# A change to a kernel

A Trainium2 kernel in raw Bass. Each change is traced through the code before it is run; then its result is given, and at the end why.

## The inputs

From the reference program:

~~~python
kernel_name = 'mk_hybrid_d2_jaxref_r8_2f08df'
~~~

The reference program's inputs, by name, type and shape:

~~~text
L0_attn_a_hidden_states: float32 [1, 1024, 256]
L0_attn_a_Wq: float32 [256, 256]
L0_attn_a_bq: float32 [256]
L0_attn_a_Wk: float32 [256, 256]
L0_attn_a_bk: float32 [256]
L0_attn_a_Wv: float32 [256, 256]
L0_attn_a_bv: float32 [256]
L0_attn_a_Wo: float32 [256, 256]
L0_attn_a_bo: float32 [256]
L0_attn_a_truth_gate: float32 [1]
L0_attn_a_balance_gate: float32 [1]
L0_attn_a_order_gate: float32 [1]
L0_attn_a_justice_gate: float32 [1]
L0_attn_a_harmony_gate: float32 [1]
L0_attn_b_Wq: float32 [256, 192]
L0_attn_b_Wk: float32 [256, 192]
L0_attn_b_Wv: float32 [256, 384]
L0_attn_b_Wa: float32 [256, 6]
L0_attn_b_Wb: float32 [256, 6]
L0_attn_b_Wg: float32 [256, 384]
L0_attn_b_Wo: float32 [384, 256]
L0_attn_b_conv_wq: float32 [192, 4]
L0_attn_b_conv_wk: float32 [192, 4]
L0_attn_b_conv_wv: float32 [384, 4]
L0_attn_b_A_log: float32 [6]
L0_attn_b_dt_bias: float32 [6]
L0_attn_b_norm_weight: float32 [64]
L0_ffn_W_up: float32 [1024, 256]
L0_ffn_W_gate: float32 [1024, 256]
L0_ffn_W_down: float32 [256, 1024]
L1_attn_a_key: float32 [2, 256, 256]
L1_attn_a_value: float32 [2, 256, 256]
L1_attn_a_Wqkv: float32 [768, 256]
L1_attn_a_Wproj: float32 [256, 256]
L1_attn_a_bproj: float32 [256]
L1_attn_b_Wqd: float32 [256, 64]
L1_attn_b_Wqu: float32 [64, 256]
L1_attn_b_Wqr: float32 [64, 1024]
L1_attn_b_Wkvd: float32 [256, 64]
L1_attn_b_Wku: float32 [64, 256]
L1_attn_b_Wvu: float32 [64, 256]
L1_attn_b_Wkr: float32 [256, 64]
L1_attn_b_Wo: float32 [256, 256]
L1_ffn_gate_w: float32 [8, 256]
L1_ffn_w_up: float32 [704, 256]
L1_ffn_w_gate: float32 [704, 256]
L1_ffn_w_down: float32 [256, 704]
L1_ffn_up_A: float32 [8, 16, 256]
L1_ffn_up_B: float32 [8, 704, 16]
L1_ffn_gate_A: float32 [8, 16, 256]
L1_ffn_gate_B: float32 [8, 704, 16]
L1_ffn_down_A: float32 [8, 16, 704]
L1_ffn_down_B: float32 [8, 256, 16]
~~~

## The kernel

This version passes the check below. Parts that the changes do not touch are left out, as marked.

~~~python
from contextlib import ExitStack
import numpy as np
import concourse.bass as bass
from concourse import mybir
F32 = mybir.dt.float32
BF16 = mybir.dt.bfloat16
U32 = mybir.dt.uint32
ALU = mybir.AluOpType
ACT = mybir.ActivationFunctionType
AX = mybir.AxisListType
P = 128
S = 1024
D = 256
NT = S // P
KT = D // P
HALF = 512
NH2 = S // HALF
# ... lines 18 to 21 left out
class Core:
    def __init__(self, nc, ctx):
        self.nc, self.ctx, self.n, self.sems = nc, ctx, 0, []
        self.X = self.sb("x_tokens", [P, NT, D], F32)
        self.XNT = self.sb("xn_features", [P, KT, S], F32)
# ... lines 27 to 37 left out
        self.psum = self.ps("psum", [P, 8, HALF], F32)
# ... lines 39 to 52 left out
        self.retired += self.sems
        self.sems, self.next_sems = self.next_sems, []
    def clear_retired(self):
        self.nc.clear_and_free_semaphores(self.retired)
        self.retired = []
# ... lines 58 to 68 stand in the diff
        self.xn_act, self.xn_dve, self.turned, self.taken = (
            sem(n) for n in ("xn_by_act", "xn_by_dve", "transposed", "taken"))
        self.taken_last = sem("second_features_of_last_taken") if split else None
    def stats(self, dve, t):
        dve.bn_stats(self.core.stats[:, t, :], self.core.X[:, t, :]).then_inc(self.summed, 1)
# ... lines 74 to 77 left out
    def inverse(self, dve, p):
        core, two, t = self.core, slice(2 * p, 2 * p + 2), 2 * p + 1
        dve.wait_ge(self.std_done, p + 1)
        dve.reciprocal(core.rstd[:, two], core.std[:, two]).then_inc(self.rstd_done, 1)
# ... lines 82 to 84 left out
        if p not in self.odd_by_act:
            dve.tensor_scalar(self.xn[:, t, :], core.X[:, t, :], core.mv[:, t, 0:1], core.rstd[:, t:t + 1],
                              ALU.subtract, ALU.mult).then_inc(self.xn_dve, 1)
# ... lines 88 to 112 left out
        core = self.core
# ... lines 114 to 120 left out
    def act(self, act):
        core = self.core
        def take(p):
# ... lines 124 to 128 left out
            act.activation(core.XNT[:, :, 2 * p * P:(2 * p + 2) * P],
                           core.psum[:, self.bank + p, :].rearrange("p (f n) -> p f n", f=KT), ACT.Copy).then_inc(self.taken, 1)
# ... lines 131 to 151 left out
    def pe(self, pe, p):
# ... lines 153 to 156 left out
        split = self.split and p == self.PAIRS - 1
# ... lines 158 to 167 left out
    def keep_busy(self, pe, bank, n, tiles=2):
# ... lines 169 to 171 left out
    def pe_behind(self, pe, t):
        behind = t - self.behind - 1
        if behind >= 0 and behind % 2 == 0:
            self.pe(pe, behind // 2)
        if t == NT - 1:
            for p in range(behind // 2 + 1, self.PAIRS):
# ... lines 178 to 183 left out
                elif p == self.PAIRS - 1:
                    self.keep_busy(pe, self.bank + p, self.awaited)
# ... lines 186 to 189 left out
def load_inputs(nc, core, x_dram, loads, gates, first):
    X, ident = core.X, core.ident
    zeroed, made = core.sem("ident_zeroed"), core.sem("consts_made")
    x_loaded = [core.sem(f"x_loaded_{p}") for p in range(Norm.PAIRS)]
    with ExitStack() as tmp:
        norm = Norm(core, "in", tmp, split=False)
        spare = core.sb("spare_root", [P, 1], F32, tmp)
        with nc.Block() as block:
# ... lines 198 to 220 left out
            def _(pe):
# ... lines 222 to 224 left out
                for p in range(Norm.PAIRS):
                    norm.pe(pe, p)
                    if p == 2:
                        pe.wait_ge(norm.taken, 2)
# ... lines 229 to 244 left out
class Ternary:
    HEADS_EACH, FROM = HEADS // 3, 1
    def __init__(self, core, sources, scope):
        self.core, self.sources = core, sources
# ... lines 249 to 253 left out
        core, n = self.core, KT * DE // SLICES
# ... lines 255 to 259 left out
        self.half = core.sb("half_scales", [P, 2], F32, scope)
        self.loaded = [core.sem(f"ternary_w{i}_loaded") for i in range(3)]
# ... lines 262 to 281 left out
    def pool(self, pool):
        steps = [0]
        def link(instruction):
            steps[0] += 1
            instruction.then_inc(self.total, 1)
            pool.wait_ge(self.total, steps[0])
        for i, signs in enumerate((self.ups, self.gates, self.downs)):
# ... lines 289 to 297 left out
            for j in range(SLICES):
# ... lines 299 to 306 left out
                pool.tensor_tensor(flat[:, j, :], self.high[:, j % 2, :], self.side[:, j % 2, :],
                                   ALU.subtract).then_inc(self.signed, 1)
def ternary_ffn(nc, core, tag, weights, loads, early=None):
    scale, ups, gates, downs = weights.scale, weights.ups, weights.gates, weights.downs
    X, XNT, psum = core.X, core.XNT, core.psum
# ... lines 312 to 316 left out
    with ExitStack() as tmp:
# ... lines 318 to 323 left out
        norm = Norm(core, tag, tmp, early=early)
        cols = lambda half: slice(half * HALF, (half + 1) * HALF)
        units = [(e, half) for half in range(NH2) for e in range(NE)]
        with nc.Block() as block:
# ... lines 328 to 375 left out
            def _(act):
                for half in range(NH2):
                    act.activation(XP[:, 0, 0, cols(half)], XNT[:, 0, cols(half)], ACT.Copy).then_inc(x_high, 1)
# ... lines 379 to 398 left out
            def _(dve):
                for half in range(NH2):
                    dve.tensor_copy(XP[:, 0, 1, cols(half)], XNT[:, 1, cols(half)]).then_inc(x_high_last, 1)
                    for k in range(KT):
                        dve.wait_ge((x_high, x_high_last)[k], half + 1)
                        dve.tensor_tensor(xr[:, k, cols(half)], XNT[:, k, cols(half)], XP[:, 0, k, cols(half)],
                                          ALU.subtract).then_inc(x_rest, 1)
                    for k in range(KT):
                        dve.wait_ge(x_mid, half * KT + k + 1)
                        dve.tensor_tensor(XP[:, 2, k, cols(half)], xr[:, k, cols(half)], XP[:, 1, k, cols(half)],
                                          ALU.subtract).then_inc(x_low, 1)
                for u in range(len(units) + 2):
# ... lines 411 to 418 left out
                    if 1 <= u <= len(units):
# ... lines 420 to 423 left out
                        dve.tensor_tensor(hr[:, (u - 1) % 2, :], h32[:, (u - 1) % 2, :], HP[:, 0, e, cols(half)],
                                          ALU.subtract).then_inc(h_rest, 1)
                    if u >= 2:
                        e, half = units[u - 2]
                        dve.wait_ge(h_mid, u - 1)
                        dve.tensor_tensor(HP[:, 2, e, cols(half)], hr[:, u % 2, :], HP[:, 1, e, cols(half)],
                                          ALU.subtract).then_inc(h_low, 1)
# ... lines 431 to 440 left out
def attention_heads(nc, core, tag, causal, V, O, q_max, k_max, keys, queries, shift_row, exp_kw,
                    shift_dt, out, mask=None, head_loads=None, prep=None, rope=None, aside=None):
    psum, ident = core.psum, core.ident
# ... lines 444 to 477 left out
    with ExitStack() as tmp:
# ... lines 479 to 494 left out
        with nc.Block() as block:
# ... lines 496 to 616 left out
            def _(dve):
# ... lines 618 to 637 left out
                def turned(h):
# ... lines 639 to 641 left out
                    if h >= 2:
                        t4 = o[:, 0:D].rearrange("p (b g d) -> p b g d", b=2, g=4)
                        dve.reciprocal(rc[:, h % 2, :, :], t4[:, :, :, HD]).then_inc(r_done, 1)
# ... lines 645 to 719 left out
                out.act(act, out_bank)
class HeadsOut:
    def __init__(self, core, tag, O, wo, OT, xn, bias=None, x_ready=None, wo_ready=None, next_loads=None, early=None):
        self.core, self.O, self.wo, self.OT, self.bias = core, O, wo, OT, bias
        self.x_ready, self.wo_ready, self.next_loads = x_ready, wo_ready, next_loads
# ... lines 725 to 731 stand in the diff
                                self.O[:, 4 * half + i, f * P:(f + 1) * P], self.core.ident[:])
        last.then_inc(self.turned, 1)
    def product(self, pe, t, k):
        last = pe.matmul(self.core.psum[:, t % 4, 0:D], self.OT[:, k, t * P:(t + 1) * P], self.wo[:, k, :],
                         start=(k == 0), stop=(k == KT - 1))
        if k == KT - 1:
            last.then_inc(self.ready, 1)
    def pe(self, pe, bank):
# ... lines 740 to 742 left out
        self.turn(pe, bank(0), 1, 0)
        self.product(pe, 0, 0)
        pe.wait_ge(self.first_kept_late, 1)
        self.turn(pe, bank(1), 1, 1)
# ... lines 747 to 754 left out
        self.norm.pe_behind(pe, NT - 1)
    def features(self, f, half):
        return self.OT[:, f, half * HALF:(half + 1) * HALF]
    def act(self, act, bank):
        bias = lambda f: 0.0 if self.bias is None else self.bias[:, f:f + 1]
        act.wait_ge(self.turned, 1)
        act.activation(self.features(0, 0), self.core.psum[:, bank(0), :], ACT.Identity, bias=bias(0)).then_inc(self.first_kept, 1)
        for half in range(NH2):
            act.wait_ge(self.turned, NH2 + half + 1)
            act.activation(self.features(1, half), self.core.psum[:, bank(half), :], ACT.Identity,
                           bias=bias(1)).then_inc(self.second_kept, 1)
        self.norm.act(act)
    def dve(self, dve, bank):
        X = self.core.X
        dve.wait_ge(self.turned, 2)
        if self.bias is None:
            dve.tensor_copy(self.features(0, 1), self.core.psum[:, bank(1), :]).then_inc(self.first_kept_late, 1)
# ... lines 772 to 776 left out
        for t in range(NT):
            dve.wait_ge(self.ready, t + 1)
            dve.tensor_tensor(X[:, t, :], self.core.psum[:, t % 4, 0:D], X[:, t, :], ALU.add).then_inc(self.added, 1)
# ... lines 780 to 792 left out
class Gates:
    def __init__(self, core, d):
        self.core, self.d = core, d
# ... lines 796 to 801 left out
        self.loaded, self.rows_in, self.squashed, self.steps, self.all_rows, self.scaled, self.exp_done = (
            core.sem("gates_" + n) for n in ("loaded", "rows_loaded", "exp", "sigmoid", "on_all_rows", "scales", "factor"))
# ... lines 804 to 810 left out
    def sigmoid(self, dve):
# ... lines 812 to 814 left out
        dve.reciprocal(self.two[:], self.two[:]).then_inc(self.steps, 1)
    def spread(self, pe):
        pe.wait_ge(self.steps, 2)
        pe.matmul(self.core.psum[:, 6, 0:2], self.core.ones[:], self.two[:], start=True, stop=True).then_inc(self.all_rows, 1)
# ... lines 819 to 833 left out
def attention16_early(sem, core, tag, wq_d, wk_d):
    wq, wk = (core.arena[:, a:a + KT * D].rearrange("p (k n) -> p k n", k=KT)
              for a in (PARTS_ARENA, PARTS_ARENA + KT * D))
    loaded, ready = sem(f"{tag}_wq_wk_loaded"), sem(f"{tag}_qk_projected")
# ... lines 838 to 846 left out
    def early(pe, half):
# ... lines 848 to 850 left out
def attention16(nc, core, tag, early, wv_d, wo_d, bo_d, gates, next_loads, aside=None, next_early=None):
    X, XNT, psum, ident = core.X, core.XNT, core.psum, core.ident
    sem = lambda n: core.sem(f"{tag}_{n}")
    wq, wk, first_loaded, _, _, project, qk_ready = early
    with ExitStack() as tmp:
# ... lines 856 to 858 left out
        with ExitStack() as tmp2:
# ... lines 860 to 868 left out
            loaded, pads = sem("loaded"), sem("pads_made")
# ... lines 870 to 881 left out
            def loads(sp):
                for w, w_d in ((wv, wv_d), (wo, wo_d)):
                    sp.dma_start(w[:], w_d.rearrange("(k p) n -> p k n", p=P)).then_inc(loaded, 16)
                sp.dma_start(bo[:], bo_d.rearrange("(a n) -> a n", a=1).broadcast_to([P, D])).then_inc(loaded, 16)
            class Prep:
                @staticmethod
                def bank(n, half):
# ... lines 889 to 926 left out
                def act(act, _):
                    copied = lambda n: dict(func=ACT.Copy, scale=scale_of(n)) if gates is None else dict(
                        func=ACT.Identity, bias=bias_of(n))
                    def high_of(n, half):
                        act.wait_ge(qk_ready, NH2 * half + n + 1)
                        act.activation(parts[:, ORDER[n], 0, cols(half)], Prep.bank(n, half), **copied(n)).then_inc(hi, 1)
# ... lines 933 to 935 left out
                    def keep_full(n, half):
                        act.wait_ge(qk_ready, NH2 * n + half + 1)
                        act.activation(full[:, n % 2, cols(half)], Prep.bank(n, half), **copied(n)).then_inc(full_done, 1)
# ... lines 939 to 970 left out
                def dve(dve, _):
                    for half in range(NH2):
                        for n in range(2):
# ... lines 974 to 979 left out
                            dve.scalar_tensor_tensor(rest[:, n, cols(half)], Prep.bank(n, half), by,
                                                     parts[:, ORDER[n], 0, cols(half)], op, ALU.subtract).then_inc(r1, 1)
                            dve.wait_ge(mid, j + 1)
                            dve.tensor_tensor(parts[:, ORDER[n], 2, cols(half)], rest[:, n, cols(half)],
                                              parts[:, ORDER[n], 1, cols(half)], ALU.subtract).then_inc(lo, 1)
                @staticmethod
                def pool(pool):
# ... lines 987 to 992 left out
                    else:
                        pool.wait_ge(gates.exp_done, 1)
                        pool.tensor_copy(V[:, :, :, HD], gates.factor[:].unsqueeze(2).broadcast_to([P, NT, HEADS])).then_inc(pads, 1)
                    pool.wait_ge(pads, 3)
                    pool.wait_ge(lo, FIRST)
                    for n in range(2, 4):
                        pool.wait_ge(hi, FIRST + n - 1)
                        pool.tensor_tensor(rest[:, n % 2, :], full[:, n % 2, :], parts[:, ORDER[n], 0, :],
                                           ALU.subtract).then_inc(r1, 1)
                        pool.wait_ge(mid, FIRST + n - 1)
                        pool.tensor_tensor(parts[:, ORDER[n], 2, :], rest[:, n % 2, :], parts[:, ORDER[n], 1, :],
                                           ALU.subtract).then_inc(lo, 1)
                    pool.wait_ge(loaded, 48)
                    for t in range(NT):
                        pool.tensor_tensor(X[:, t, :], X[:, t, :], bo[:], ALU.add).then_inc(bias_in, 1)
# ... lines 1008 to 1051 left out
            out = HeadsOut(core, tag, O, wo, full, rest[:].rearrange("p u n -> p (u n)").rearrange("p (t d) -> p t d", d=D),
                           bias=gates.bv if gates else None, x_ready=bias_in, next_loads=loads_after if next_loads else None,
                           early=next_early)
# ... lines 1055 to 1059 left out
def project_out(nc, core, tag, O, wo, next_loads, tiles=KT, OT=None, xn=None, bias=None):
    X, psum, ident = core.X, core.psum, core.ident
    turned, kept, ready, added = (core.sem(f"{tag}_{n}") for n in ("o_turned", "o_features", "proj", "added"))
    with ExitStack() as tmp:
        OT = core.sb("attended_features", [P, tiles, S], F32, tmp) if OT is None else OT
        norm = Norm(core, tag, tmp, xn, 1, behind=4, lagging=True)
        with nc.Block() as block:
# ... lines 1067 to 1074 left out
            def _(pe):
                for n in range(NH2 * tiles):
                    half, f = n // tiles, n % tiles
                    if n >= 4:
                        pe.wait_ge(kept, n - 3)
# ... lines 1080 to 1083 left out
                for t in range(NT):
                    pe.wait_ge(kept, tiles * (t // 4 + 1))
# ... lines 1086 to 1093 left out
            def _(act):
                for n in range(NH2 * tiles):
                    half, f = n // tiles, n % tiles
                    act.wait_ge(turned, n + 1)
                    act.activation(OT[:, f, half * HALF:(half + 1) * HALF], psum[:, n % 4, :], ACT.Identity,
                                   bias=0.0 if bias is None else bias[:, f:f + 1]).then_inc(kept, 1)
                norm.act(act)
            @block.vector
            def _(dve):
                for t in range(NT):
                    dve.wait_ge(ready, t + 1)
                    dve.tensor_tensor(X[:, t, :], psum[:, 4 + t % 4, 0:D], X[:, t, :], ALU.add).then_inc(added, 1)
# ... lines 1106 to 1109 left out
NF = FW // P
TAPS = 4
# ... lines 1112 to 1118 left out
CB = GH * (S // P) // NBT
# ... lines 1120 to 1122 left out
EA_ARENA = GH * NT * P
def gated_delta_early(core, tag, d):
# ... lines 1125 to 1127 left out
    cw = core.arena[:, EA_ARENA:EA_ARENA + NF * TAPS].rearrange("p (f t) -> p f t", t=TAPS)
    loaded = core.next_sem(tag + "_w_loaded")
    def loads(sp):
# ... lines 1131 to 1133 left out
        sp.dma_start(cw.rearrange("p f t -> p (f t)"), d["conv"]).then_inc(loaded, 16)
    return wqkv, wgab, cw, loaded, loads
def gated_delta(nc, core, tag, d, early):
# ... lines 1137 to 1139 left out
    X, XNT, psum, ident = core.X, core.XNT, core.psum, core.ident
    sem = lambda n: core.sem(f"{tag}_{n}")
    with ExitStack() as tmp:
# ... lines 1143 to 1155 left out
        with ExitStack() as mid_scope:
# ... lines 1157 to 1182 left out
            def turn_rows(dve, n):
                dve.transpose(MA[n].rearrange("p c t -> p (c t)"), AD[n][:].rearrange("p c j -> p (c j)")
                              ).then_inc(t_turned[n], 1)
# ... lines 1186 to 1219 left out
            with ExitStack() as tmp2:
# ... lines 1221 to 1224 left out
                with ExitStack() as tmp3:
                    sb3 = lambda n, shape, dt=F32: core.sb(n, shape, dt, tmp3)
                    wqkv, wgab, cw, loaded, _ = early
                    Y = PT[:].rearrange("p (f a) n -> p f (a n)", f=NF)
                    proj, tapped, conv = sem("proj"), sem("tap"), sem("conv")
                    silu, turned, kept = sem("silu"), sem("turned"), sem("kept")
# ... lines 1231 to 1241 left out
                    with nc.Block() as block:
# ... lines 1243 to 1248 left out
                        def _(pool):
                            pool.affine_select(out=tri[:], in_=core.ones_sq[:], compare_op=ALU.is_ge, fill=0.0,
                                               base=0, pattern=[[1, P]], channel_multiplier=-1).then_inc(tri_made, 1)
# ... lines 1252 to 1352 left out
                with ExitStack() as tmp3:
# ... lines 1354 to 1362 left out
                    with nc.Block() as block:
# ... lines 1364 to 1405 left out
                        def _(dve):
                            n = [0]
                            def link(i):
                                n[0] += 1
                                i.then_inc(ch, 1)
                                dve.wait_ge(ch, n[0])
# ... lines 1412 to 1448 left out
            with ExitStack() as tmp2:
# ... lines 1450 to 1452 left out
                turned, kept = sem("qk_turned"), [sem("qk_kept_even"), sem("qk_kept_odd")]
# ... lines 1454 to 1461 left out
                def of(a, b):
                    h, t = b
                    return a[:, NT * h:NT * (h + 2)].rearrange("p (a t) n -> p a t n", a=2)[:, :, t:t + 2]
# ... lines 1465 to 1565 left out
            TT = core.sb("t_inverse_transposed", [P, GH * NT, P], F32, mid_scope)
            nWT = core.sb("minus_w_features", [P, 2, S], F32, mid_scope)
            with ExitStack() as tmp2:
# ... lines 1569 to 1583 left out
                bank = lambda b, i: psum[:, 2 * (b % BANKS) + i, 0:CB * T32].rearrange("p (c n) -> p c n", n=T32)
# ... lines 1585 to 1588 left out
                BANKS = 3
# ... lines 1590 to 1617 left out
                def join(copy, b, **kw):
                    for q in (0, 2):
                        copy(TT[group(q), blk(b), group(q + 1)], bank(b, 1)[group(q)], **kw).then_inc(joined[b], 1)
                with nc.Block() as block:
# ... lines 1622 to 1755 left out
                    def _(act):
# ... lines 1757 to 1761 left out
                        def keep_x32(b):
                            act.wait_ge(x_in, b + 1)
                            for q in (1, 3):
                                act.activation(X32[group(q), b], bank(b, 0)[group(q)], ACT.Copy).then_inc(x_kept, 1)
# ... lines 1766 to 1769 left out
                        for n in range(2 * NH2):
# ... lines 1771 to 1773 left out
                            act.activation(QET[0:w, f, half * HALF:(half + 1) * HALF], psum[0:w, n, :], ACT.Copy).then_inc(qe_kept, 1)
# ... lines 1775 to 1838 left out
            with ExitStack() as tmp2:
# ... lines 1840 to 1854 left out
                with nc.Block() as block:
# ... lines 1856 to 1895 left out
                    def _(dve):
                        def mean_squares(t):
                            dve.wait_ge(squared, t + 1)
                            dve.reduce_sum(ms[:, t], sq[:, t % 2].rearrange("p (h c) -> p h c", c=GV), AX.X).then_inc(summed, 1)
                            dve.wait_ge(summed, t + 1)
                            dve.tensor_scalar(ms[:, t], ms[:, t], 1.0 / GV, RMS_EPS, ALU.mult, ALU.add).then_inc(ms_done, 1)
                        def norm_and_gate(t):
                            by_head = O[:, t].rearrange("p (h c) -> p h c", c=GV)
                            dve.wait_ge(rooted, t + 1)
                            dve.reciprocal(rr[:, t], ms[:, t]).then_inc(rr_done, 1)
# ... lines 1906 to 1952 left out
            project_out(nc, core, tag, O, wo, None, tiles=3,
                        OT=PT[:].rearrange("p c n -> p (c n)")[:, 0:3 * S].rearrange("p (f n) -> p f n", f=3),
                        xn=TT[:].rearrange("p c n -> p (c n)")[:, 0:NT * D].rearrange("p (t n) -> p t n", t=NT))
NX = 8
RANK = 16
TOPK = 2
# ... lines 1959 to 1962 left out
LAST = [slice(half * (DH % P), (half + 1) * (DH % P)) for half in range(NH2)]
assert 2 * (DH % P) == P
def routed_weights(core, d):
# ... lines 1966 to 1971 left out
    w = {"gate": take(KT, NX), "up": take(KT, DH), "gt": take(KT, DH), "upA": take(KT, P), "gtA": take(KT, P),
         "upB": take(DH), "gtB": take(DH), "down": take(NFT, D), "dnA": take(NFT, P), "dnB": take(D), "expert": take(P)}
    router_loaded, loaded = core.next_sem("router_loaded"), core.next_sem("routed_w_loaded")
    full = (NFT - 1) * P
    def loads(sp):
        sp.dma_start(w["gate"], d["gate"].rearrange("(k p) n -> p k n", p=P)).then_inc(router_loaded, 16)
        sp.dma_start(w["expert"], d["expert"]).then_inc(router_loaded, 16)
        for name in ("upA", "gtA", "up", "gt"):
            sp.dma_start(w[name], d[name].rearrange("(k p) n -> p k n", p=P)).then_inc(loaded, 16)
        for name in ("upB", "gtB", "dnB"):
            sp.dma_start(w[name], d[name]).then_inc(loaded, 16)
        for name in ("down", "dnA"):
            sp.dma_start(w[name][:, 0:NFT - 1, :], d[name][0:full, :].rearrange("(k p) n -> p k n", p=P)
                         ).then_inc(loaded, 16)
# ... lines 1986 to 2003 stand in the diff
    sem = lambda n: core.sem(f"{tag}_{n}")
    with ExitStack() as tmp:
        sb = lambda n, shape, dt=F32: core.sb(n, shape, dt, tmp)
        MASK = sb("expert_mask", [P, TOPK, S])
        CB = sb("weight_rows", [P, TOPK, S])
        H = sb("slot_hidden", [P, TOPK, NFT, S])
        MX = sb("mixed_hidden", [P, NFT, S])
        DL = sb("lora_down", [P, S])
        with ExitStack() as tmp2:
            sb2 = lambda n, shape, dt=F32: core.sb(n, shape, dt, tmp2)
            LG, m8 = sb2("logits", [P, NT, NX]), sb2("sorted", [P, NT, 8])
            ix, ixf = sb2("indices", [P, NT, 8], U32), sb2("indices_f", [P, NT, TOPK])
            pm, gm, ps_, rs = (sb2(n, [P, TOPK]) for n in ("part_max", "all_max", "part_sum", "inv_sum"))
            ev, cw = sb2("exp_top", [P, NT, TOPK]), sb2("weights", [P, NT, TOPK])
            mk = sb2("wide_rows", [P, 2, TOPK, NT, P])
            lg_in, lg_out, top, idx, ch = sem("logits"), sem("logits_kept"), sem("top"), sem("index"), sem("chain")
            pmax, gmax, dif, ex, tot, tot_in = sem("part_max"), sem("all_max"), sem("dif"), sem("exp"), sem("part_sum"), sem("total")
            wide, turned, kept = sem("wide"), sem("turned"), sem("kept")
            tot_read = sem("total_read")
            Z = sb2("lora_in", [P, 2, TOPK, S])
            sil, gc = sb2("silu", [P, 2, HALF]), sb2("gate_weighted", [P, 2, HALF])
            MD = sb2("mask_differences", [P, S])
            d1 = MD
            d_in, d_part, d_done, out_in, added = sem("d_in"), sem("d_part"), sem("d_done"), sem("out_in"), sem("added")
            norm = Norm(core, tag, tmp2, early=next_layer.early) if out_dram is None else None
            D_BANK, OUT_BANK = ((6, 7), (4, 5)), (6, 7, 4, 5)
            z_in, z_done, up_in, silu, gated, hid, mixed = (sem(n) for n in
                ("z_in", "z_done", "up_in", "silu", "gated", "hidden", "mixed"))
# ... lines 2032 to 2037 stand in the diff
                if half is None:
                    return [(LAST[h], slice(FT[f][0], DH), kept_in(h)) for h in range(NH2)]
                return [(slice(0, P), slice(FT[f][0], FT[f][0] + P), kept_in(half))]
            steps = [(0, 0)] + [s for p in range(1, NP) for s in ((p, 0), (p - 1, 1))] + [(NP - 1, 1)]
            at = {s: i for i, s in enumerate(steps)}
            with nc.Block() as block:
                @block.sync
                def _(sp):
                    if next_layer:
                        next_layer.loads(sp)
                    if out_dram is not None:
                        for p in range(NT // 2):
                            sp.wait_ge(added, 2 * p + 2)
                            sp.dma_start(out_dram[2 * p * P:(2 * p + 2) * P, :].rearrange("(t p) d -> p t d", p=P),
                                         X[:, 2 * p:2 * p + 2, :]).then_inc(core.stored, 16)
                        sp.wait_ge(core.stored, 16 * (NT // 2))
# ... lines 2054 to 2064 stand in the diff
                                lora_part(half, j, k)
                    def base_part(p, j):
                        for kk in range(KT):
                            for rows, features, cols in tiles(p):
                                pe.matmul(psum[rows, 2 * (p % BUF) + j, :], w[("up", "gt")[j]][:, kk, features],
                                          XNT[:, kk, cols], start=(kk == 0), stop=False, skip_group_check=True)
                    def base(p):
                        for j in range(2):
                            base_part(p, j)
                    def turn_rows(kind, half):
                        pe.wait_ge(wide, 2 * half + kind + 1)
                        for k in range(TOPK):
                            n = TOPK * (2 * half + kind) + k
                            if n >= 2:
                                pe.wait_ge(kept, n - 1)
                            for j in range(4):
                                last = pe.transpose(psum[:, 4 + n % 2, j * P:(j + 1) * P],
                                                    mk[:, kind, k, 4 * half + j, :], ident[:])
                            last.then_inc(turned, 1)
                    if router_loaded:
# ... lines 2085 to 2108 stand in the diff
                        if (p, k) == (2, 0):
                            pe.wait_ge(kept, 2 * TOPK * NH2)
                        if k == 0 and p >= BUF:
                            pe.wait_ge(silu, at[p - BUF, 1] + 1)
                            pe.wait_ge(gated, at[p - BUF, 1] + 1)
                        if k == 0 and p >= 2:
                            base(p)
                        if f == 0:
                            pe.wait_ge(z_done, 2 * TOPK * half + 2 * (k + 1))
# ... lines 2118 to 2120 left out
                        for j, wl in enumerate(("upB", "gtB")):
                            for rows, features, cols in tiles(p):
                                last = pe.matmul(psum[rows, 2 * (p % BUF) + j, :], w[wl][:, features], Z[:, j, k, cols],
                                                 start=False, stop=True, skip_group_check=True)
                            last.then_inc(up_in, 1)
                    def lora_down(half):
                        for k in range(TOPK):
                            for f in range(NFT - 1):
                                last = pe.matmul(psum[:, D_BANK[half][k], :], w["dnA"][:, f, :],
                                                 H[:, k, f, half * HALF:(half + 1) * HALF],
# ... lines 2131 to 2137 left out
                    for k in range(TOPK):
                        for half in range(NH2):
                            last = pe.matmul(psum[:, D_BANK[half][k], :], w["dnA"][LAST[half], NFT - 1, :],
                                             H[LAST[half], k, NFT - 1, 0:HALF], start=(half == 1), stop=(half == 0),
# ... lines 2142 to 2146 left out
                    for t in range(NT):
                        bank = OUT_BANK[t % 4]
# ... lines 2149 to 2164 left out
                def _(pool):
                    pool.wait_ge(pmax, 1)
                    pool.partition_all_reduce(gm[:], pm[:], P, bass.bass_isa.ReduceOp.max).then_inc(gmax, 1)
# ... lines 2168 to 2174 left out
                def _(act):
                    act.wait_ge(dif, 1)
                    act.activation(ev[:], ev[:], ACT.Exp).then_inc(ex, 1)
                    def keep_rows(half):
                        for kind, o in enumerate((MASK, CB)):
                            for k in range(TOPK):
                                n = TOPK * (2 * half + kind) + k
                                act.wait_ge(turned, n + 1)
                                act.activation(o[:, k, half * HALF:(half + 1) * HALF], psum[:, 4 + n % 2, :],
                                               ACT.Copy).then_inc(kept, 1)
                    keep_rows(0)
                    for i, (p, k) in enumerate(steps):
# ... lines 2187 to 2191 left out
                        act.activation(sil[:, i % 2, :], psum[:, 2 * (p % BUF), :], ACT.Silu).then_inc(silu, 1)
                    if norm:
                        norm.act(act)
                @block.vector
                def _(dve):
                    c = [0]
                    def link(i):
# ... lines 2199 to 2220 stand in the diff
                                if kind:
                                    last = dve.tensor_scalar(mk[:, 1, k, t, :], core.ones_sq[:], cw[:, t, k:k + 1], None, ALU.mult)
                                else:
# ... lines 2224 to 2246 stand in the diff
                    for i, (p, k) in enumerate(steps):
                        half, f = pairs[p]
                        dve.wait_ge(up_in, 2 * i + 2)
                        for rows, _, cols in tiles(p):
                            last = dve.tensor_tensor(gc[rows, i % 2, :], psum[rows, 2 * (p % BUF) + 1, :], CB[rows, k, cols],
# ... lines 2252 to 2257 left out
                        if i == 1:
                            lora_masked(1)
                            dve.wait_ge(kept, 2 * TOPK * NH2)
                    if next_layer:
                        next_layer.rotate_weights(dve)
                    for half in range(NH2):
                        cols = slice(half * HALF, (half + 1) * HALF)
                        for k, o in enumerate((DL, d1)):
                            dve.wait_ge(d_in, 2 * half + k + 1)
                            dve.tensor_tensor(o[:, cols], psum[:, D_BANK[half][k], :], MASK[:, k, cols],
# ... lines 2268 to 2270 left out
                    for t in range(NT):
                        dve.wait_ge(out_in, t + 1)
                        dve.tensor_tensor(X[:, t, :], psum[:, OUT_BANK[t % 4], 0:D], X[:, t, :], ALU.add).then_inc(added, 1)
                        if norm:
                            dve.wait_ge(added, t + 1)
                            norm.dve(dve, t)
# ... lines 2277 to 2282 left out
class LatentEarly:
    def __init__(self, core, tag, d, scope):
        self.core, self.d = core, d
# ... lines 2286 to 2289 left out
        self.loaded, self.l_in = core.next_sem(tag + "_first_loaded"), core.next_sem(tag + "_l_in")
# ... lines 2291 to 2311 left out
    def early(self, pe, half):
        pe.wait_ge(self.loaded, 96)
        self.latents(pe, half)
def latent_attention(nc, core, tag, d, early, next_loads, next_early):
    X, XNT, psum, ident = core.X, core.XNT, core.psum, core.ident
# ... lines 2317 to 2319 left out
    with ExitStack() as tmp:
# ... lines 2321 to 2323 left out
        with ExitStack() as tmpA:
# ... lines 2325 to 2336 left out
            loaded, masks_made, pads = sem("loaded"), sem("masks_made"), sem("pads_made")
# ... lines 2338 to 2619 left out
            out = HeadsOut(core, tag, O, wo, qT, kT[:].rearrange("p f n -> p (f n)").rearrange("p (t d) -> p t d", d=D),
                           wo_ready=wo_loaded, early=next_early)
# ... lines 2622 to 2627 left out
def build(nc, a, out):
    with ExitStack() as ctx:
        core = Core(nc, ctx)
        of = lambda prefix: {k[2:]: a[k] for k in a if k.startswith(prefix)}
# ... lines 2632 to 2638 left out
        delta = gated_delta_early(core, "gd", of("g_"))
        ternary_ffn(nc, core, "f0", ternary, delta[-1])
        core.layer_done()
        gated_delta(nc, core, "gd", of("g_"), delta)
        core.layer_done()
        early = attention16_early(core.next_sem, core, "ac", a["c_wq"], a["c_wk"])
        ternary_ffn(nc, core, "f1", ternary, early[3], early[4])
        ternary_scope.close()
# ... lines 2647 to 2659 stand in the diff
    c = np.ascontiguousarray
    i = {k: np.asarray(v) for k, v in inputs.items()}
    a = {
        "x": c(i["L0_attn_a_hidden_states"][0]),
        "a_wq": c(i["L0_attn_a_Wq"].T), "a_wk": c(i["L0_attn_a_Wk"].T), "a_wv": c(i["L0_attn_a_Wv"].T),
# ... lines 2665 to 2716 left out
~~~

## The check

Each version is built for the chip and then run in the instruction-level simulator with its race detector on. The run must end, and the outputs must be finite and agree with the reference within bounds. A version can fail by a data race, a semaphore race, a deadlock, NaN or inf, wrong values, a read of memory that it has not written, or a refusal by the build. The simulator fills memory that was never written with NaN and refuses most reads of bytes that still belong to an earlier tile.

## Change 1, to the kernel above

~~~diff
--- before.py
+++ after.py
@@ -58,11 +58,11 @@
 class Norm:
     PAIRS = NT // 2
     def __init__(self, core, tag, scope, room=None, awaited=2, early=None, behind=3, bank=0,
-                 lagging=False, fill=(0, 0), afterwards=None, split=True):
+                 lagging=False, fill=(0, 0), afterwards=None, split=True, odd_by_act=0):
         self.core, sem, self.awaited, self.early, self.behind = core, lambda n: core.sem(f"{tag}_next_{n}"), awaited, early, behind
         self.bank, self.lagging, self.fill, self.afterwards, self.split = bank, lagging, fill, afterwards, split
         self.other = 0 if lagging else 1
-        self.odd_by_act = range(2 if lagging else 0)
+        self.odd_by_act = range(odd_by_act)
         self.xn = core.sb("xn", [P, NT, D], F32, scope) if room is None else room
         self.summed, self.mv_done, self.std_done, self.rstd_done, self.shift_done = (
             sem(n) for n in ("summed", "mean_var", "std", "rstd", "shift"))
@@ -725,7 +725,8 @@
         self.turned, self.first_kept, self.first_kept_late, self.second_kept, self.ready, self.added = (
             core.sem(f"{tag}_{n}") for n in ("o_turned", "first_features_kept", "first_features_kept_late",
                                              "second_features_kept", "proj", "added"))
-        self.norm = Norm(core, tag, None, xn, 1, behind=NT - 1, bank=4, lagging=True, fill=(2, 3), afterwards=early)
+        self.norm = Norm(core, tag, None, xn, 1, behind=NT - 1, bank=4, lagging=True, fill=(2, 3), afterwards=early,
+                         odd_by_act=2)
     def turn(self, pe, bank, f, half):
         for i in range(4):
             last = pe.transpose(self.core.psum[:, bank, i * P:(i + 1) * P],
@@ -1986,18 +1987,20 @@
             for half in range(NH2):
                 sp.dma_start(w[name][LAST[half], NFT - 1, :], d[name][full:DH, :]).then_inc(loaded, 16)
     return w, loads, router_loaded, loaded, 16 * (4 + 3 + 2 * 3)
-LOGITS_BANK = 1
+LOGITS_BANK = (1, 6)
 def logits_of(pe, core, w, t):
     for k in range(KT):
-        last = pe.matmul(core.psum[:, LOGITS_BANK, t * NX:(t + 1) * NX], core.XNT[:, k, t * P:(t + 1) * P],
+        last = pe.matmul(core.psum[:, LOGITS_BANK[t // 4], t * NX:(t + 1) * NX], core.XNT[:, k, t * P:(t + 1) * P],
                          w["gate"][:, k, :], start=(k == 0), stop=(k == KT - 1))
     return last
-def routed_early(core, w, router_loaded):
+EARLY_LORA_BANK = 2
+def lora_early(core, w, loaded=None, all_loaded=None):
     def early(pe, half):
-        if router_loaded:
-            pe.wait_ge(router_loaded, 32)
-        for t in range(4 * half, 4 * half + 4):
-            logits_of(pe, core, w, t)
+        if loaded:
+            pe.wait_ge(loaded, all_loaded)
+        for k in range(KT):
+            pe.matmul(core.psum[:, EARLY_LORA_BANK, :], w["upA"][:, k, :], core.XNT[:, k, half * HALF:(half + 1) * HALF],
+                      start=(k == 0), stop=(k == KT - 1))
     return early
 def routed_ffn(nc, core, tag, w, router_loaded, loaded, all_loaded, next_layer, out_dram=None):
     X, XNT, psum, ident = core.X, core.XNT, core.psum, core.ident
@@ -2032,6 +2035,7 @@
             mask_diff = sem("mask_difference")
             pairs = [(half, f) for half in range(NH2) for f in range(NFT - 1)] + [(None, NFT - 1)]
             NP, BUF = len(pairs), 3
+            LORA_BANK = ((EARLY_LORA_BANK, 2 * BUF + 1), (2 * BUF, 2 * BUF + 1))
             kept_in = lambda half: slice(0, HALF) if half is None else slice(half * HALF, (half + 1) * HALF)
             def tiles(p):
                 half, f = pairs[p]
@@ -2054,11 +2058,12 @@
                 @block.tensor
                 def _(pe):
                     def lora_part(half, j, k):
-                        last = pe.matmul(psum[:, 2 * BUF + j, :], w[("upA", "gtA")[j]][:, k, :],
+                        last = pe.matmul(psum[:, LORA_BANK[half][j], :], w[("upA", "gtA")[j]][:, k, :],
                                          XNT[:, k, half * HALF:(half + 1) * HALF], start=(k == 0), stop=(k == KT - 1))
                         if k == KT - 1:
                             last.then_inc(z_in, 1)
                     def lora_in(half):
+                        pe.wait_ge(lg_out, NH2)
                         for j in range(2):
                             pe.wait_ge(z_done, TOPK + 1 + j)
                             for k in range(KT):
@@ -2085,24 +2090,25 @@
                         pe.wait_ge(router_loaded, 32)
                     if loaded:
                         pe.wait_ge(loaded, all_loaded)
-                    lora_part(0, 0, 0)
-                    for t in range(4, NT):
-                        last = logits_of(pe, core, w, t)
-                    last.then_inc(lg_in, 1)
-                    for n in range(1, 2 * KT):
-                        lora_part(0, n // KT, n % KT)
+                    for half in range(NH2):
+                        for t in range(4 * half, 4 * half + 4):
+                            last = logits_of(pe, core, w, t)
+                        last.then_inc(lg_in, 1)
+                        lora_part(0, 1, half)
+                    base_part(0, 0)
+                    turn_rows(0, 0)
                     pe.wait_ge(tot, 1)
                     pe.matmul(psum[:, 3, 0:TOPK], core.ones_sq[:], ps_[:], start=True, stop=True).then_inc(tot_in, 1)
-                    base_part(0, 0)
-                    turn_rows(0, 0)
                     pe.wait_ge(lg_out, 1)
                     base_part(0, 1)
-                    turn_rows(1, 0)
                     for p, k in steps:
                         half, f = pairs[p]
                         if (p, k) == (1, 0):
+                            pe.wait_ge(z_done, 2 * TOPK - 1)
+                            base_part(1, 0)
+                            turn_rows(1, 0)
                             pe.wait_ge(tot_read, 1)
-                            base(1)
+                            base_part(1, 1)
                             turn_rows(0, 1)
                             turn_rows(1, 1)
                             lora_in(1)
@@ -2199,22 +2205,21 @@
                         c[0] += 1
                         i.then_inc(ch, 1)
                         dve.wait_ge(ch, c[0])
-                    dve.wait_ge(lg_in, 1)
-                    dve.tensor_copy(LG[:].rearrange("p t n -> p (t n)"), psum[:, LOGITS_BANK, 0:NT * NX]).then_inc(lg_out, 1)
-                    dve.wait_ge(lg_out, 1)
-                    for t in range(NT):
-                        dve.max(m8[:, t, :], LG[:, t, :]).then_inc(top, 1)
-                    dve.wait_ge(top, NT)
-                    dve.reduce_max(pm[:], m8[:, :, 0:TOPK].rearrange("p t k -> p k t"), AX.X).then_inc(pmax, 1)
-                    for t in range(NT):
-                        dve.max_index(ix[:, t, :], m8[:, t, :], LG[:, t, :]).then_inc(idx, 1)
-                    dve.wait_ge(idx, NT)
-                    dve.wait_ge(gmax, 1)
-                    dve.tensor_tensor(ev[:], m8[:, :, 0:TOPK], gm[:].unsqueeze(1).broadcast_to([P, NT, TOPK]),
-                                      ALU.subtract).then_inc(dif, 1)
-                    link(dve.tensor_copy(ixf[:], ix[:, :, 0:TOPK]))
-                    dve.wait_ge(ex, 1)
-                    dve.reduce_sum(ps_[:], ev[:].rearrange("p t k -> p k t"), AX.X).then_inc(tot, 1)
+                    def top_two(half):
+                        tiles_of = slice(4 * half, 4 * half + 4)
+                        dve.wait_ge(lg_in, half + 1)
+                        dve.tensor_copy(LG[:, tiles_of, :].rearrange("p t n -> p (t n)"),
+                                        psum[:, LOGITS_BANK[half], 4 * half * NX:4 * (half + 1) * NX]).then_inc(lg_out, 1)
+                        dve.wait_ge(lg_out, half + 1)
+                        for t in range(4 * half, 4 * half + 4):
+                            dve.max(m8[:, t, :], LG[:, t, :]).then_inc(top, 1)
+                        dve.wait_ge(top, 4 * (half + 1))
+                        if half:
+                            dve.reduce_max(pm[:], m8[:, :, 0:TOPK].rearrange("p t k -> p k t"), AX.X).then_inc(pmax, 1)
+                        for t in range(4 * half, 4 * half + 4):
+                            dve.max_index(ix[:, t, :], m8[:, t, :], LG[:, t, :]).then_inc(idx, 1)
+                        dve.wait_ge(idx, 4 * (half + 1))
+                        link(dve.tensor_copy(ixf[:, tiles_of, :], ix[:, tiles_of, 0:TOPK]))
                     def spread(kind, half):
                         for k in range(TOPK):
                             for t in range(4 * half, 4 * half + 4):
@@ -2224,23 +2229,34 @@
                                     last = dve.tensor_scalar(mk[:, 0, k, t, :], w["expert"], ixf[:, t, k:k + 1], ALPHA,
                                                              ALU.is_equal, ALU.mult)
                         last.then_inc(wide, 1)
+                    top_two(0)
                     spread(0, 0)
-                    dve.wait_ge(tot_in, 1)
-                    dve.reciprocal(rs[:], psum[:, 3, 0:TOPK]).then_inc(tot_read, 1)
-                    dve.wait_ge(tot_read, 1)
-                    link(dve.tensor_tensor(cw[:], ev[:], rs[:].unsqueeze(1).broadcast_to([P, NT, TOPK]), ALU.mult))
-                    spread(1, 0)
+                    top_two(1)
+                    dve.wait_ge(gmax, 1)
+                    dve.tensor_tensor(ev[:], m8[:, :, 0:TOPK], gm[:].unsqueeze(1).broadcast_to([P, NT, TOPK]),
+                                      ALU.subtract).then_inc(dif, 1)
+                    dve.wait_ge(ex, 1)
+                    dve.reduce_sum(ps_[:], ev[:].rearrange("p t k -> p k t"), AX.X).then_inc(tot, 1)
+                    def weigh():
+                        dve.wait_ge(tot_in, 1)
+                        dve.reciprocal(rs[:], psum[:, 3, 0:TOPK]).then_inc(tot_read, 1)
+                        dve.wait_ge(tot_read, 1)
+                        link(dve.tensor_tensor(cw[:], ev[:], rs[:].unsqueeze(1).broadcast_to([P, NT, TOPK]), ALU.mult))
                     def lora_masked(half):
                         cols = slice(half * HALF, (half + 1) * HALF)
-                        dve.wait_ge(kept, 2 * TOPK * half + TOPK)
-                        dve.tensor_tensor(MD[:, cols], MASK[:, 1, cols], MASK[:, 0, cols], ALU.subtract).then_inc(mask_diff, 1)
-                        dve.wait_ge(mask_diff, half + 1)
                         for k, m in enumerate((MASK[:, 0, cols], MD[:, cols])):
+                            dve.wait_ge(kept, 2 * TOPK * half + k + 1)
+                            if k:
+                                dve.tensor_tensor(m, MASK[:, 1, cols], MASK[:, 0, cols], ALU.subtract).then_inc(mask_diff, 1)
+                                dve.wait_ge(mask_diff, half + 1)
                             for j in range(2):
-                                dve.wait_ge(z_in, 2 * half + j + 1)
-                                dve.tensor_tensor(Z[:, j, k, cols], psum[:, 2 * BUF + j, :], m, ALU.mult
+                                if half or j:
+                                    dve.wait_ge(z_in, 2 * half + j)
+                                dve.tensor_tensor(Z[:, j, k, cols], psum[:, LORA_BANK[half][j], :], m, ALU.mult
                                                   ).then_inc(z_done, 1)
                     lora_masked(0)
+                    weigh()
+                    spread(1, 0)
                     for kind in range(2):
                         spread(kind, 1)
                     dve.wait_ge(kept, 2 * TOPK)
@@ -2647,13 +2663,13 @@
         core.layer_done()
         routed, routed_loads, *routed_sems = routed_weights(core, of("r_"))
         attention16(nc, core, "ac", early, a["c_wv"], a["c_wo"], a["c_bo"], None, routed_loads,
-                    next_early=routed_early(core, routed, routed_sems[0]))
+                    next_early=lora_early(core, routed, *routed_sems[1:]))
         core.layer_done()
         with ExitStack() as latent_scope:
             early = LatentEarly(core, "la", of("m_"), latent_scope)
             routed_ffn(nc, core, "r0", routed, *routed_sems, early)
             core.layer_done()
-            latent_attention(nc, core, "la", of("m_"), early, None, routed_early(core, routed, None))
+            latent_attention(nc, core, "la", of("m_"), early, None, lora_early(core, routed))
         core.layer_done()
         routed_ffn(nc, core, "r1", routed, None, None, 0, None, out)
 def lay_out(inputs):
~~~

### Trace

1. The hunks in order.
- `Norm`: `odd_by_act` becomes a parameter, default 0. `HeadsOut` passes 2 as before; the lagging norm of `project_out` goes from `range(2)` to `range(0)`.
- `LOGITS_BANK = (1, 6)`: tiles 0..3 to bank 1, tiles 4..7 to bank 6.
- `lora_early` replaces `routed_early`: the previous layer computes `upA` for half 0 into bank 2.
- `LORA_BANK = ((2, 7), (6, 7))`; `lora_part` uses it; `lora_in` gains `wait_ge(lg_out, NH2)`.
- PE start: all logits inside the layer, `lg_in` counts to 2, `lora_part(0, 0, ·)` is gone, the `tot` matmul moves behind `turn_rows(0, 0)`, `turn_rows(1, 0)` moves into step (1, 0).
- DVE: `top_two(half)`, `weigh`, reworked waits in `lora_masked`.
- `build`: `lora_early` gets `loaded` and `all_loaded`.

2. `project_out` norm. `inverse` tests `if p not in self.odd_by_act`, so DVE now normalises the odd tile of all four pairs and increments `xn_dve` four times. The matching waits in `pe` and `act` are left out (lines 131 to 167). The printed test keys on `odd_by_act`, not on `lagging`.

3. Early matmul into bank 2. `early(pe, half)` writes the whole bank whatever `half` is, so a call with half 1 would overwrite half 0. The call site is left out. The old layer code computed only `range(4, NT)` itself, so tiles 0..3 came from the hook, which fits one call with half 0. In `HeadsOut`, `product` uses banks `t % 4`; bank 2 is last read by the DVE add of t = 6. The hook reads `XNT` of half 0, which the norm's ACT work copies out of PSUM from the transposes of `pe_behind(pe, NT - 1)`. The old hook wrote bank 1, last read at t = 5. Whether the hook stands behind `added` for t = 6 lies in left-out lines; this stays open. `fill=(2, 3)` may name counts or banks; its use is left out too. The weights are covered by `wait_ge(loaded, all_loaded)`, 208 = 13 transfers of 16: 4 + 3 + 2 × (1 + 2).

4. Logits. Half 0 writes bank 1 columns 0:32, half 1 writes bank 6 columns 32:64. `top_two` reads `4 * half * NX:4 * (half + 1) * NX`, the same ranges, after `lg_in` ≥ half + 1. Each tile is a group of two consecutive matmuls, start then accumulate, so later starts clear bits of finished groups only. While DVE copies bank 1, PE writes banks 7, 6, 7 and 0: no shared bank. Bank 1 is next written by `base_part(0, 1)`, behind `wait_ge(lg_out, 1)`. Bank 6 is next written in `lora_in(1)`, behind `lg_out` ≥ 2.

5. `lora_part(0, 1, half)` uses `half` as k: k = 0 starts bank 7, the logits go to bank 6, k = 1 accumulates and raises `z_in` to 1. No start touches bank 7 between the two. `lora_in(1)` raises `z_in` to 2 (bank 6) and 3 (bank 7). DVE waits `2 * half + j`: (0, 1) needs 1, (1, 0) needs 2, (1, 1) needs 3. All match. (0, 0) has no wait; its bank 2 was written in the previous block, ahead of matmuls whose `turned` increments lead to `kept` ≥ 1. The Trainium skill, PSUM — Partial Sum Buffer, states that matmuls start and complete in program order, which covers that read.

6. `z_done` for half 0: (k0, j0) = 1 bank 2, (k0, j1) = 2 bank 7, (k1, j0) = 3 bank 2, (k1, j1) = 4 bank 7. `base_part(1, 0)` writes bank `2 * (1 % 3) + 0` = 2 after `z_done` ≥ `2 * TOPK - 1` = 3, the last read of bank 2. `lora_in(1)` writes bank 7 after `z_done` ≥ 4. `base_part(1, 1)` writes bank 3 after `tot_read`, the read of `psum[:, 3, 0:TOPK]`. Both are closed by those waits.

7. `wide` order on DVE: `spread(0, 0)` = 1, `spread(1, 0)` = 2, `spread(0, 1)` = 3, `spread(1, 1)` = 4, against the wait `2 * half + kind + 1`: equal. `turned` numbers n = 0, 1, then 2, 3, then 4..7 keep their PE order, banks 4 and 5 guarded by `kept` ≥ n − 1. `spread(1, ·)` reads `cw` after the `link` in `weigh`; `spread(0, 1)` reads `ixf` after the `link` in `top_two(1)`. `reduce_max` over all of `m8` runs after `top` ≥ 8. `MD` is written at k = 1 after `kept` ≥ 2 and read after `mask_diff`.

8. Is there a cycle through ACT? ACT order: wait `dif`, Exp, `keep_rows(0)` for n = 0..3, then the steps. `dif` needs `gmax`, which needs `pmax` from `top_two(1)`, which needs `lg_in` = 2; PE gives that before any wait on DVE. `turn_rows(0, 0)` needs `wide` = 1 only. After Exp, ACT keeps n = 0, 1, DVE gives `tot`, then `lora_masked(0)` passes on `kept` 1 and 2 and reaches `z_done` = 4. PE does the `tot` matmul, and `weigh` and `spread(1, 0)` follow.

9. The moved `turn_rows(1, 0)`. `steps` = (0,0), (1,0), (0,1), (2,0), ... ACT blocks at n = 2 on `turned` ≥ 3, which now comes in step (1, 0). PE must first finish step (0, 0): its printed waits are `z_done` ≥ 2 for f = 0, k = 0, met in step 8; `p >= BUF` and `p >= 2` are false. Lines 2118 to 2120 are left out; a wait there on `silu` or `gated` for step 0 would have no producer before `up_in` even in the old order. PE then passes `z_done` ≥ 3 and `wide` ≥ 2, transposes n = 2, 3 with `kept` ≥ 1, 2. DVE emits `wide` 3 and 4 with no further wait, then waits `kept` ≥ 4, which ACT gives. `turn_rows(0, 1)` needs `kept` 3 and 4, available. `turn_rows(1, 1)` needs `kept` 5 and 6, from `keep_rows(1)`, whose place in ACT's loop is left out (2187 to 2191); its position relative to `turn_rows(0, 1)` and `up_in` of step 0 is unchanged, and `up_in` = 2 comes before step (1, 0). No cycle follows from the printed lines.

10. Accumulation. Bank 0 starts in `base_part(0, 0)`, bank 2 in `base_part(1, 0)`; the work between them and their `upB` matmuls starts only banks 1, 3, 4, 5, 6, 7. Bank 3's total is overwritten by a fresh start. No new buffers, and DVE reads keep one PSUM input.

11. Weighing. Every printed bank reuse and counter closes. The riskiest printed access is the overwrite of bank 2 by `base_part(1, 0)`, closed by `pe.wait_ge(z_done, 2 * TOPK - 1)`. What stays open is in left-out lines: the early write of bank 2 against the add of t = 6, and the norm's `xn_dve` counts. The forecast is a pass, with a race on bank 2 as the first alternative.

Verdict before the run: it passes the check (chance of passing: 72 in 100).

### Result

The version passed the check. It also gave the right result on a Trainium2 chip.

## Why change 1 passed

A near version failed with a data race:

~~~text
PsumBankConflict: PSUM bank conflict (core 0): DVE READ(psum) and the earlier PE WRITE(psum) both use PSUM bank 1, partitions 0-31, and nothing orders them: the earlier instruction is PE instruction #7453 and engine DVE is only synchronized with PE instructions through #7444.
Prior Instruction I-14478 :  PE Matmult out=[dt.float32@psum_set+568:[[4096, 128], [1, 8]]] in=[dt.float32@arena_12_set+8:[[7440, 128], [1, 8]], dt.float32@xn_features_2_set+1920:[[2048, 128], [1, 128]]] start_tensor_calc=False stop_tensor_calc=True tile_size=(128, 128) tile_position=(0, 0)  update:S[r0_logits_413]++1
[cut]
~~~

From that version to this one:

~~~diff
--- before.py
+++ after.py
@@ -1988,8 +1988,8 @@
                 sp.dma_start(w[name][LAST[half], NFT - 1, :], d[name][full:DH, :]).then_inc(loaded, 16)
     return w, loads, router_loaded, loaded, 16 * (4 + 3 + 2 * 3)
-LOGITS_BANK = 1
+LOGITS_BANK = (1, 6)
 def logits_of(pe, core, w, t):
     for k in range(KT):
-        last = pe.matmul(core.psum[:, LOGITS_BANK, t * NX:(t + 1) * NX], core.XNT[:, k, t * P:(t + 1) * P],
+        last = pe.matmul(core.psum[:, LOGITS_BANK[t // 4], t * NX:(t + 1) * NX], core.XNT[:, k, t * P:(t + 1) * P],
                          w["gate"][:, k, :], start=(k == 0), stop=(k == KT - 1))
     return last
@@ -2064,4 +2064,5 @@
                             last.then_inc(z_in, 1)
                     def lora_in(half):
+                        pe.wait_ge(lg_out, NH2)
                         for j in range(2):
                             pe.wait_ge(z_done, TOPK + 1 + j)
@@ -2099,5 +2100,5 @@
                     pe.wait_ge(tot, 1)
                     pe.matmul(psum[:, 3, 0:TOPK], core.ones_sq[:], ps_[:], start=True, stop=True).then_inc(tot_in, 1)
-                    pe.wait_ge(lg_out, 2)
+                    pe.wait_ge(lg_out, 1)
                     base_part(0, 1)
                     for p, k in steps:
@@ -2209,5 +2210,5 @@
                         dve.wait_ge(lg_in, half + 1)
                         dve.tensor_copy(LG[:, tiles_of, :].rearrange("p t n -> p (t n)"),
-                                        psum[:, LOGITS_BANK, 4 * half * NX:4 * (half + 1) * NX]).then_inc(lg_out, 1)
+                                        psum[:, LOGITS_BANK[half], 4 * half * NX:4 * (half + 1) * NX]).then_inc(lg_out, 1)
                         dve.wait_ge(lg_out, half + 1)
                         for t in range(4 * half, 4 * half + 4):
~~~

The weak point is the split of the logits into two halves. `top_two(0)` copies from PSUM after `dve.wait_ge(lg_in, half + 1)` with `lg_in` at 1, while PE goes on to the logits of tiles 4..7.

With `LOGITS_BANK = 1`, both used bank 1 at disjoint columns, 0:32 read and 32:64 written. The message names a PE write of width 8 at `psum_set+568`, which is 512 + 7 × 8: tile 7 in bank 1, the matmul that raises `lg_in` to 2. The DVE read is cut, but the message fixes it: DVE is synchronized with PE through #7444 and the write is #7453, nine instructions later, which is `lora_part(0, 1, 0)` plus the 4 × 2 matmuls of tiles 4..7. The read is therefore the copy of half 0, ordered only behind the first increment.

The rule comes from the message and from the Trainium skill, PSUM — Partial Sum Buffer: two engines on one bank × quadrant collide even at disjoint columns, with wrong reads on trn2. In the old kernel one copy waited for all eight tiles.

`LOGITS_BANK = (1, 6)` sends tiles 4..7 to bank 6. Bank 6 is next written by `lora_part(1, 0, k)`, behind `pe.wait_ge(lg_out, NH2)`. Of the two logits copies only the first now reads bank 1, so `pe.wait_ge(lg_out, 1)` ahead of `base_part(0, 1)` suffices. No run shown here has the logits in bank 6 without the wait in `lora_in`.

The trace in hindsight. Step 4 decided it: during the copy of bank 1, PE writes banks 7, 6, 7 and 0, and the `lg_out` waits guard both reuses. No numbered count is false.

Step 11 named `base_part(1, 0)` on bank 2 as "the riskiest printed access"; the near version broke on the logits bank instead. Steps 2, 3 and 9 rested on left-out lines: the `xn_dve` waits, the single call of `early` with half 0, its order behind the add of t = 6, and the place of `keep_rows(1)`. The pass settles all four for the simulator, and the chip result was right.

To carry over. When a PSUM result is split so that DVE copies one part while PE still writes the next, check that the parts lie in different banks (or quadrants), since disjoint columns do not separate them. Then find the next writer of each bank and the wait on the copy's semaphore that precedes it.
